# A change to a kernel

A Trainium2 kernel in raw Bass. Each change is traced through the code before it is run; then its result is given, and at the end why.

## The inputs

From the reference program:

~~~python
kernel_name = 'mk_recurrent_d2_jaxref_r8_2af2d1'
~~~

The reference program's inputs, by name, type and shape:

~~~text
L0_attn_x: float32 [8, 512, 128]
L0_attn_Wq: float32 [128, 128]
L0_attn_bq: float32 [128]
L0_attn_Wk: float32 [128, 128]
L0_attn_bk: float32 [128]
L0_attn_Wv: float32 [128, 128]
L0_attn_bv: float32 [128]
L0_attn_Wp: float32 [128, 128]
L0_attn_bp: float32 [128]
L0_ffn_gate_w: float32 [128, 8]
L0_ffn_w_gate: float32 [8, 128, 256]
L0_ffn_w_up: float32 [8, 128, 256]
L0_ffn_w_down: float32 [8, 256, 128]
L0_ffn_ws_gate: float32 [128, 256]
L0_ffn_ws_up: float32 [128, 256]
L0_ffn_ws_down: float32 [256, 128]
L1_attn_Wq: float32 [256, 128]
L1_attn_Wk: float32 [256, 128]
L1_attn_Wv: float32 [128, 128]
L1_attn_Wo: float32 [128, 128]
L1_ffn_cn_w1: float32 [128, 128]
L1_ffn_cn_b1: float32 [128]
L1_ffn_cn_w2: float32 [128, 64]
L1_ffn_cn_b2: float32 [64]
L1_ffn_cn_w3: float32 [64, 32]
L1_ffn_cn_b3: float32 [32]
L1_ffn_cn_w4: float32 [32, 1]
L1_ffn_cn_b4: float32 [1]
L1_ffn_gc_w1: float32 [128, 64]
L1_ffn_gc_b1: float32 [64]
L1_ffn_gc_w2: float32 [64, 32]
L1_ffn_gc_b2: float32 [32]
L1_ffn_gc_w3: float32 [32, 1]
L1_ffn_gc_b3: float32 [1]
L1_ffn_adaptive_range: float32 [1]
~~~

## The kernel

This version passes the check below. Parts that the changes do not touch are left out, as marked.

~~~python
from contextlib import ExitStack
import numpy as np
import concourse.bass as bass
from concourse import mybir
F32 = mybir.dt.float32
BF16 = mybir.dt.bfloat16
F32R = mybir.dt.float32r
U32 = mybir.dt.uint32
I32 = mybir.dt.int32
ALU = mybir.AluOpType
ACT = mybir.ActivationFunctionType
AX_X = mybir.AxisListType.X
P = 128
C = 128
B, T = 8, 512
TT = T // P
NT = B * TT
H, DH = 16, 8
DQ1 = 16
GH = 4
NG = H // GH
STRIP = P // GH
NCOMP = C + H
STEPS = NG * TT
PAIRS = ((0, 0), (0, 1), (1, 0), (1, 1), (0, 2), (2, 0))
KROWS = 96
HALVES = ((0, 0), (0, 1), (1, 0))
HROWS = DH * len(HALVES)
# ... lines 29 to 44 left out
def wait(engine, semaphore, count):
    if isinstance(count, int) and count <= 0:
        return
    engine.wait_ge(semaphore, count)
def shape_constants():
# ... lines 50 to 53 left out
    for g in range(NG):
        for j in range(GH):
            h, at = GH * g + j, STRIP * j + (DH + 1) * (g % 2)
# ... lines 57 to 60 left out
    for j in range(GH):
        for c in range(NG):
            h, at = GH * j + c, STRIP * j + (DH + 1) * (c % 2)
# ... lines 64 to 66 left out
    sign = np.ones((P, 1), np.float32)
# ... lines 68 to 77 left out
def build_program(nc, io):
    with ExitStack() as whole:
        def keep(name, shape, dt=F32):
            return whole.enter_context(nc.sbuf_tensor(name, shape, dt))
        S = {}
        S["bank"] = [whole.enter_context(nc.psum_tensor(f"bank{i}", [P, T], F32)) for i in range(2)]
        S["quad"] = whole.enter_context(nc.psum_tensor("quad", [P, 4, T], F32))
# ... lines 85 to 115 left out
        S["spread"] = [nc.dram_tensor(f"spread{i}", (2, GH, NG, STRIP, T), F32).ap() for i in range(2)]
# ... lines 117 to 121 left out
def attention0(nc, io, S):
    scale = DH ** -0.5
    with ExitStack() as ctx:
        def sb(name, shape, dt=F32):
            return ctx.enter_context(nc.sbuf_tensor("a0_" + name, shape, dt))
        def sem(name):
            return ctx.enter_context(nc.semaphore("a0_" + name))
        full = [sb(f"full{i}", [P, T]) for i in range(2)]
        parts = [sb(f"parts{i}", [P, 2, T], F32R) for i in range(2)]
        qs, ks = ([S[name][i // 2][:, 8 * (i % 2):8 * (i % 2) + 8, :].rearrange("p h t -> p (h t)").bitcast(F32)
# ... lines 132 to 137 left out
        nparts = sb("nparts", [DQ1, 2, P], F32R)
# ... lines 139 to 144 left out
        top, total, inv, lead, top0, top1, norm = (sb(n, [P, NT]) for n in ("top", "total", "inv", "lead", "top0", "top1", "norm"))
        second_w, place = sb("second_w", [P, NT]), sb("place", [P, NT])
        HALF = NT // 2
        before = [sb(f"before{i}", [P, HALF + NT, E]) for i in range(2)]
        used, full_units, first_unit, last_unit = sb("used", [P, E, MOST]), *(sb(n, [P, E]) for n in ("full_units", "first_unit", "last_unit"))
        earlier, passed, expert = sb("earlier", [P, E, E]), sb("passed", [P, ROOM, E - 1]), sb("expert", [P, ROOM])
        slot = [sb(f"slot{k}", [P, NT], I32) for k in range(TOPK)]
        padded, packed = sem("padded"), sem("packed")
        placed, first_in, second_set, second_in = sem("placed"), sem("first_in"), sem("second_set"), sem("second_in")
        w, sign, diff, binary, weights = (probs[:, n, :].rearrange("p (n c) -> p n c", n=4) for n in range(5))
        w1 = probs[:, 5:7, :].rearrange("p n t -> p (n t)").rearrange("p (n c) -> p n c", c=C)
        alpha = sb("alpha", [P, 8])
        biases, laid = sb("biases", [1, 2, C]), sb("laid", [1, 2, C])
        laid_out = sem("laid_out")
        loaded, loaded_vp, loaded1 = sem("wqk_loaded"), sem("wvp_loaded"), sem("w1_loaded")
        ident_in, small = sem("ident_in"), sem("small_loaded")
        signed, summed, meaned, differed = sem("signed"), sem("summed"), sem("meaned"), sem("differed")
        rebuilt, multiplied = sem("rebuilt"), sem("multiplied")
        qk_bias_mm, qk_bias = sem("qk_bias_mm"), sem("qk_bias")
# ... lines 164 to 175 stand in the diff
        n_high = sem("n_high")
        av_mm, o_read = sem("av_mm"), sem("o_read")
        bias_mm, bias_done = sem("bias_mm"), sem("bias_done")
        zeroed, filled = sem("zeroed"), sem("filled")
        rec = sem("rec")
# ... lines 181 to 186 left out
        QUADS = B * NG
        LAST = QUADS * TT
        AHEAD = 8
        STACK = 16 * 2
        WRITES = 16 * 2 * len(HALVES)
        ROWS = 16 * 2 * GH
# ... lines 193 to 195 left out
            return (3, 7) if b == 0 else (9, 11)
        def values_at(b):
            return 11 if b == 0 else 13
        units = []
# ... lines 200 to 205 stand in the diff
                units.append(("gather", s // 16 - 1, GATHER_AT.index(s % 16)))
            if s >= 16 and s % 16 == PROJECT_AT:
                units.append(("proj", s // 16 - 1, 0))
            if s == COUNT_AT:
# ... lines 210 to 221 stand in the diff
            cols += [("s", s, j) for j in range(GH)]
            if t == TURN_AT and b >= 1:
                cols.append(("y", b - 1, 0))
            if t in qk_at(b) and b + LEAD < B:
                cols.append(("qk", b + LEAD, qk_at(b).index(t)))
            if t == values_at(b) and b + 1 < B:
                cols.append(("v", b + 1, 0))
        cols.append(("y", B - 1, 0))
        col_no = {u: n for n, u in enumerate(cols)}
# ... lines 231 to 234 left out
        def tiles(c):
            return slice(TT * c, TT * (c + 1))
        @block.sync
        def _(sp):
            def spread(b, op):
# ... lines 240 to 245 stand in the diff
                wait(sp, written, WRITES * (b + 1))
                if b == 0:
# ... lines 248 to 260 stand in the diff
                          .then_inc(rows_in[quad % 2], 16)
            def load_net(name, source, times):
                dst, a = S["net"][name], io["L1_ffn_" + source]
                for n in range(times):
                    rows = a.shape[0]
                    sp.dma_start(dst[rows * n:rows * (n + 1), :], a).then_inc(S["net_in"], 16)
            def load_bias(k, source, times):
                a = io["L1_ffn_" + source].rearrange("(c o) -> c o", o=1)
                for n in range(times):
                    rows = a.shape[0]
                    sp.dma_start(S["net"]["bias"][rows * n:rows * (n + 1), k:k + 1], a).then_inc(S["net_in"], 16)
# ... lines 272 to 284 left out
            sp.dma_start(S["bp"][:, :], io["L0_attn_bp"].rearrange("(o c) -> o c", o=1).broadcast_to([P, C])).then_inc(small, 16)
            wait(sp, ones_set, 2)
            for spread_ in S["spread"]:
                for op in range(2):
                    sp.dma_start(spread_[op, :, NG - 1].rearrange("r m t -> m r t"), yn[:, :, :].rearrange("p t c -> p (t c)"))\
                      .then_inc(ones_in, 16)
            for c in range(3, B):
                load_x(c)
# ... lines 293 to 301 stand in the diff
                    sp.dma_start(w1[:, 2 * n + k, :], src).then_inc(loaded1, 16)
# ... lines 303 to 308 stand in the diff
                        max_rows(NG * b + 2 + c)
                    if c == 2 and b + LEAD < B:
                        spread(b + LEAD, 0)
                        spread(b + LEAD, 1)
                    if c == 3 and b + LEAD < B:
                        stack(b + LEAD)
# ... lines 315 to 317 left out
            for k, (source, times) in enumerate((("cn_b1", 1), ("cn_b2", 2), ("cn_b3", 4))):
# ... lines 319 to 321 left out
            for k, source in ((3, "cn_b4"), (6, "gc_b3"), (7, "adaptive_range")):
                sp.dma_start(S["net"]["bias"][:, k:k + 1], io["L1_ffn_" + source].rearrange("(o c) -> o c", o=1).broadcast_to([P, 1]))\
                  .then_inc(S["net_in"], 16)
        @block.gpsimd
        def _(pool):
            def split_one(b, op, done):
                f, pt = full[op], parts[op]
                wait(pool, col_free, col_no["qk", b, op] + 1)
                if b >= 1:
                    wait(pool, written, WRITES * b)
# ... lines 332 to 342 stand in the diff
                pool.memset(va[i][:, :, :, :].bitcast(U32), 0).then_inc(zeroed, 1)
                pool.memset(nmax[i][:, :], 0.0)
                pool.memset(before[i][:, 0:HALF, :], 0.0)
                pool.wait_ge(zeroed, i + 1)
                pool.memset(va[i][:, :, 0::2, DH:DH + 1], 1.0)
                pool.memset(va[i][:, :, 1::2, 2 * DH + 1:2 * DH + 2], 1.0).then_inc(filled, 1)
            pool.wait_ge(ident_in, 48)
# ... lines 350 to 361 stand in the diff
                pads = io["shape_constants"][:, CONST_COLS + PAIR_COLS:]
                pool.dma_start(S["sorted"][P * PADS * m:P * PADS * (m + 1), :].rearrange("(p n) c -> p (n c)", p=P), pads).then_inc(padded, 16)
            def pack_weights(n):
                if n < 2:
# ... lines 366 to 372 left out
            def sort_rows(k, t, done):
                pool.indirect_dma_start(S["sorted"], bass.IndirectOffsetOnAxis(ap=slot[k][:, t:t + 1], axis=0),
                                        S["rows"][:, t, :], None).then_inc(done, 16)
# ... lines 376 to 378 left out
            for s in range(LAST):
# ... lines 380 to 389 left out
                if s >= SORT_STEP and k < TOPK:
                    if k == 0 and n == 0:
                        pool.wait_ge(scaled, B)
# ... lines 393 to 395 left out
                    if k == 1 and n == 0:
                        pool.wait_ge(first_in, 16 * NT)
# ... lines 398 to 404 left out
            pool.wait_ge(second_in, 16 * NT)
        @block.tensor
        def _(pe):
            def q_k(b, op):
                n = col_no["qk", b, op]
                wait(pe, col_free, max(n - 2, col_no["x", b, 0] + 1))
                pe.matmul(col_bank(n)[:, :], wT[:, op * C:(op + 1) * C], S["xnT"][:, T * b:T * (b + 1)], start=True, stop=True)\
                  .then_inc(col_mm, 1)
# ... lines 413 to 419 left out
            def gates(h):
                n = col_no["gates", h, 0]
                wait(pe, small, 48)
                wait(pe, col_free, max(n - 2, col_no["x", GH * h + GH - 1, 0] + 1))
                for j in range(GH):
                    c = GH * h + j
                    last = pe.matmul(col_bank(n)[STRIP * j:STRIP * (j + 1), :], S["gate"][:, :], S["xnT"][:, T * c:T * (c + 1)],
                                     start=True, stop=True, skip_group_check=True)
                last.then_inc(col_mm, 1)
            def logits():
                n = row_no["logits", 0, 0]
                wait(pe, row_free, n - 1)
                wait(pe, col_free, col_no["gates", 1, 0] + 1)
# ... lines 433 to 436 left out
            def output_bias():
                wait(pe, small, 48)
                wait(pe, col_free, col_no["w", 1, 0] + 1)
                pe.matmul(S["quad"][:, 2, 0:C], S["bv"][:, 0:1].broadcast_to([C, P]), wT[:, 3 * C:4 * C],
                          start=True, stop=True).then_inc(bias_mm, 1)
            def maxima(m, i):
# ... lines 443 to 449 stand in the diff
                    r = 2 * (1 - i) + k
                    at = slice(STRIP * r, STRIP * r + HROWS)
                    last = pe.matmul(row_slot(n)[:, k, :], qs[b % 4][at, c, qt * P:(qt + 1) * P].bitcast(F32R),
                                     ks[b % 4][at, c, :].bitcast(F32R), start=True, stop=True)
                last.then_inc(row_mm, 1)
            def turn(quad):
                n = row_no["turn", quad, 0]
                wait(pe, row_free, max(n - 1, row_no["max", TT * quad + TT - 1, 1] + 1))
                pe.transpose(row_slot(n)[:, 0, 0:P], nmax[quad % 2][:, :], S["ident"]).then_inc(row_mm, 1)
            def score(s, j):
                n = col_no["s", s, j]
                quad, kt = s // TT, s % TT
                b, c = quad // NG, quad % NG
                if kt == 0 and j == 0:
                    wait(pe, rows_in[quad % 2], ROWS * (quad // 2 + 1))
                wait(pe, col_free, n - 2)
                at = slice(STRIP * j, STRIP * j + HROWS + 2)
                pe.matmul(col_bank(n)[:, :], ks[b % 4][at, c, kt * P:(kt + 1) * P].bitcast(F32R),
                          qs[b % 4][at, c, :].bitcast(F32R), start=True, stop=True).then_inc(col_mm, 1)
            def weigh(s, part):
                b, c, kt = s // 16, s % 16 // TT, s % TT
                if part == 0:
                    wait(pe, col_free, col_no["s", s, GH - 1] + 1)
                    if kt == 0 and c % 2 == 0:
                        wait(pe, o_read, 2 * b + c // 2)
                at = slice(T // 2 * part, T // 2 * (part + 1))
# ... lines 476 to 481 left out
            def gather(b, u):
                n = row_no["gather", b, u]
                wait(pe, row_free, n - 1)
# ... lines 485 to 493 left out
            def turn_y(b):
                n = col_no["y", b, 0]
                wait(pe, col_free, n - 2)
                wait(pe, row_free, row_no["gather", b, 1] + 1)
# ... lines 498 to 500 left out
            def project(b):
                n = row_no["proj", b, 0]
                wait(pe, row_free, n - 1)
# ... lines 504 to 508 left out
            def count():
                n = row_no["count", 0, 0]
                pe.wait_ge(route_step, 18)
                wait(pe, row_free, n - 1)
                chosen = both[:, :, :].rearrange("p t e -> p (t e)")
                pe.matmul(row_slot(n)[:, 0, 0:NT * E], S["tri"], chosen, start=True, stop=True)
                pe.matmul(row_slot(n)[:, 1, 0:NT * E], S["ones"], chosen, start=True, stop=True).then_inc(row_mm, 1)
            def turn_w(k):
                n = col_no["w", k, 0]
                pe.wait_ge(multiplied, k + 1)
# ... lines 519 to 522 left out
            def turn_x(c):
                n = col_no["x", c, 0]
                pe.wait_ge(scaled, c + 1)
                wait(pe, col_free, n - 2)
                for t in range(TT):
                    last = pe.transpose(col_bank(n)[:, t * P:(t + 1) * P], x[:, TT * c + t, :], S["ident"])
                last.then_inc(col_mm, 1)
            def turn_w1(k):
                n = col_no["w1", k, 0]
                pe.wait_ge(loaded1, 16 * 6)
                wait(pe, col_free, n - 2)
                for i in range(4 - 2 * k):
                    last = pe.transpose(col_bank(n)[:, i * P:(i + 1) * P], w1[:, 4 * k + i, :], S["ident"])
                last.then_inc(col_mm, 1)
            pe.wait_ge(ident_in, 48)
            turn_w(0)
            pe.wait_ge(laid_out, 2)
# ... lines 540 to 543 left out
            turn_x(0)
            q_k(0, 0)
            q_k(0, 1)
            turn_x(1)
            turn_w(1)
            q_k(1, 0)
            q_k(1, 1)
# ... lines 551 to 587 stand in the diff
                score(s, 1)
                if s + AHEAD < LAST:
                    maxima(s + AHEAD, 0)
                if s >= 1:
                    weigh(s - 1, 0)
                score(s, 2)
                score(s, 3)
                if s + AHEAD < LAST:
                    maxima(s + AHEAD, 1)
# ... lines 597 to 600 left out
                if t in qk_at(b) and b + LEAD < B:
                    q_k(b + LEAD, qk_at(b).index(t))
# ... lines 603 to 619 left out
        def _(act):
            def read_qk(b, op):
# ... lines 622 to 627 left out
                act.activation(full[op][:, :], col_bank(n)[:, :], ACT.Identity, bias=S["bqk"][:, op:op + 1]).then_inc(col_free, 1)
            def read_v(b):
# ... lines 630 to 635 left out
                act.activation(va[b % 2][:, :, 1::2, DH + 1:2 * DH + 1], got[:, :, 1::2, :], ACT.Copy).then_inc(col_free, 1)
            def exps(s):
                for j in range(GH):
# ... lines 639 to 642 left out
                    act.activation(probs[:, (GH * s + j) % 8, :], col_bank(n)[:, :], ACT.Exp, scale=scale).then_inc(col_free, 1)
            def read_o(b, half):
                wait(act, av_mm, 16 * b + 8 * half + 8)
                if b >= 2 and half == 0:
                    wait(act, row_mm, row_no["gather", b - 2, 1] + 1)
                act.activation(osb[b % 2][:, half, :], av[:, :], ACT.Copy).then_inc(o_read, 1)
            def read_y(b):
                n = col_no["y", b, 0]
                wait(act, col_mm, n + 1)
                if b >= 1:
                    wait(act, row_mm, row_no["proj", b - 1, 0] + 1)
                act.activation(yT[:, :], col_bank(n)[:, :], ACT.Copy).then_inc(col_free, 1)
            def root(c):
                act.wait_ge(varied, c + 1)
                act.activation(std[:, tiles(c)], vare[:, tiles(c)], ACT.Sqrt).then_inc(rooted, 1)
            def store(c):
# ... lines 659 to 664 stand in the diff
                act.activation(by_expert[:, h, :], col_bank(n)[:, :], ACT.Copy).then_inc(col_free, 1)
            act.dma_start(S["x"][:, 0:TT, :], io["L0_attn_x"].rearrange("b (t p) c -> b p t c", p=P)[0]).then_inc(S["x_loaded"][0], 16)
            act.dma_start(w[:, 2, :], io["L0_attn_Wv"]).then_inc(loaded_vp, 16)
            act.dma_start(w[:, 3, :], io["L0_attn_Wp"]).then_inc(loaded_vp, 16)
            act.wait_ge(loaded, 32)
            act.activation(sign[:, 0:2, :], w[:, 0:2, :], ACT.Sign).then_inc(signed, 1)
            act.wait_ge(loaded_vp, 32)
            act.activation(sign[:, 2:4, :], w[:, 2:4, :], ACT.Sign).then_inc(signed, 1)
            root(0)
            n = col_no["w", 0, 0]
            act.wait_ge(col_mm, n + 1)
            for op in range(2):
                last = act.activation(wT[:, op * C:(op + 1) * C].rearrange("p (d c r) -> p r c d", d=DH, c=NG),
                                      col_bank(n)[:, op * C:(op + 1) * C].rearrange("p (r c d) -> p r c d", r=GH, c=NG), ACT.Copy)
            last.then_inc(col_free, 1)
# ... lines 680 to 702 stand in the diff
            read_qk(2, 1)
            for k in range(2):
                n = col_no["w1", k, 0]
                act.wait_ge(col_mm, n + 1)
                act.activation(S["w1T"][:, T * k:T + 2 * P * k], col_bank(n)[:, 0:T - 2 * P * k], ACT.Copy).then_inc(col_free, 1)
            for s in range(LAST):
# ... lines 709 to 726 left out
        def _(dve):
            def measure(c):
                dve.wait_ge(S["x_loaded"][c], 16)
                for t in range(TT * c, TT * (c + 1)):
                    last = dve.bn_stats(out=stats[:, t, :], in_=x[:, t, :])
                last.then_inc(measured, 1)
                dve.wait_ge(measured, c + 1)
                for t in range(TT * c, TT * (c + 1)):
                    last = dve.bn_aggr(out=mean_var[:, t, :], in_=stats[:, t, :])
                last.then_inc(joined, 1)
                dve.wait_ge(joined, c + 1)
                dve.tensor_scalar(vare[:, tiles(c)], mean_var[:, tiles(c), 1], EPS_LN, None, ALU.add).then_inc(varied, 1)
            def invert(c):
                dve.wait_ge(rooted, c + 1)
                dve.reciprocal(rstd[:, tiles(c)], std[:, tiles(c)]).then_inc(inverted, 1)
            def scale(c):
                dve.wait_ge(inverted, c + 1)
                for t in range(TT * c, TT * (c + 1)):
# ... lines 745 to 796 stand in the diff
                quad, qt = m // TT, m % TT
                at = 2 * TT * (1 - i) + qt
                wait(dve, row_mm, n + 1)
                dve.tensor_reduce(nmax[quad % 2][:, at:at + 2 * TT:TT], row_slot(n)[:, :, :], AX_X, ALU.max, negate=True)\
                   .then_inc(row_free, 1)
            def split_max(quad):
                n = row_no["turn", quad, 0]
                wait(dve, row_mm, n + 1)
                if quad >= 1:
                    wait(dve, rows_in[(quad - 1) % 2], ROWS * ((quad - 1) // 2 + 1))
                m = row_slot(n)[0:DQ1, 0, 0:P]
                dve.tensor_copy(nparts[:, 0, :], m).then_inc(n_high, 1)
                wait(dve, n_high, quad + 1)
                dve.tensor_tensor(nparts[:, 1, :], m, nparts[:, 0, :], ALU.subtract).then_inc(row_free, 1)
            def divide(b, u):
                n = row_no["gather", b, u]
# ... lines 813 to 818 left out
                dve.tensor_tensor(yn[:, 2 * u:2 * u + 2, :].rearrange("p k (h d) -> p k h d", d=DH),
                                  m[:, :, 0:C].rearrange("p k (h d) -> p k h d", d=DH),
                                  rden[:, u, :, :, None].broadcast_to([P, 2, H, DH]), ALU.mult).then_inc(row_free, 1)
            def read_s(b):
                n = row_no["proj", b, 0]
                wait(dve, row_mm, n + 1)
                dve.tensor_tensor(S["s"][:, TT * b:TT * (b + 1), :], row_slot(n)[:, 0, :].rearrange("p (t c) -> p t c", t=TT),
                                  S["bp"][:, None, :].broadcast_to([P, TT, C]), ALU.add).then_inc(row_free, 1)
            def over(a):
                return a[:, :, None].broadcast_to([P, NT, E])
            def read_logits():
                n = row_no["logits", 0, 0]
                wait(dve, row_mm, n + 1)
                for h, (done, by) in enumerate(((route_step, 1), (row_free, 1))):
                    dve.tensor_copy(prob[:, HALF * h:HALF * (h + 1), :].rearrange("p (j m) e -> p j m e", j=GH),
                                    row_slot(n)[:, h, :].rearrange("p (m j q) -> p j m q", m=TT, j=GH)[:, :, :, 0:E]).then_inc(done, by)
            rev = S["rev"].rearrange("p (o e) -> p o e", o=1).broadcast_to([P, NT, E])
            def choose(n):
                if n == 2:
                    dve.wait_ge(route_step, 1)
                    wait(dve, row_free, row_no["logits", 0, 0] + 1)
                    dve.tensor_reduce(top[:, :], prob[:, :, :], AX_X, ALU.max).then_inc(route_step, 1)
                elif n == 3:
                    dve.wait_ge(route_step, 2)
                    dve.tensor_tensor(shifted[:, :, :], prob[:, :, :], over(top), ALU.subtract).then_inc(route_step, 1)
                elif n == 4:
                    dve.wait_ge(r_exponents, 1)
                    dve.tensor_reduce(total[:, :], expo[:, :, :], AX_X, ALU.add).then_inc(route_step, 1)
# ... lines 847 to 849 left out
                elif n == 6:
                    dve.wait_ge(route_step, 5)
                    dve.tensor_tensor(prob[:, :, :], expo[:, :, :], over(inv), ALU.mult).then_inc(route_step, 1)
# ... lines 853 to 858 left out
                elif n == 9:
                    dve.wait_ge(route_step, 8)
                    dve.tensor_tensor(expo[:, :, :], mark[:, :, :], rev, ALU.mult).then_inc(route_step, 1)
# ... lines 862 to 867 left out
                elif n == 12:
                    dve.wait_ge(route_step, 11)
                    dve.scalar_tensor_tensor(out=shifted[:, :, :], in0=first_of[:, :, :], scalar=-2.0, in1=prob[:, :, :],
                                             op0=ALU.mult, op1=ALU.add).then_inc(route_step, 1)
# ... lines 872 to 877 left out
                elif n == 15:
                    dve.wait_ge(route_step, 14)
                    dve.tensor_tensor(expo[:, :, :], mark[:, :, :], rev, ALU.mult).then_inc(route_step, 1)
# ... lines 881 to 886 left out
                elif n == 18:
                    dve.wait_ge(route_step, 17)
                    dve.tensor_tensor(both[:, :, :], first_of[:, :, :], second_of[:, :, :], ALU.add).then_inc(route_step, 1)
            def counted():
                n = row_no["count", 0, 0]
                wait(dve, row_mm, n + 1)
                dve.tensor_copy(mark[:, :, :], row_slot(n)[:, 0, 0:NT * E].rearrange("p (t e) -> p t e", e=E)).then_inc(route_step, 1)
                dve.tensor_copy(before[0][:, HALF:, :], row_slot(n)[:, 1, 0:NT * E].rearrange("p (t e) -> p t e", e=E)).then_inc(row_free, 1)
            def add_tiles(n):
                reach, a, z = 1 << n, before[n % 2], before[(n + 1) % 2]
                if n == 0:
                    wait(dve, row_free, row_no["count", 0, 0] + 1)
                    dve.wait_ge(filled, 2)
                dve.wait_ge(route_step, 19 + n)
                dve.tensor_tensor(z[:, HALF:, :], a[:, HALF:, :], a[:, HALF - reach:HALF + NT - reach, :], ALU.add).then_inc(route_step, 1)
            def allot(n):
# ... lines 903 to 908 left out
                elif n == 25:
                    dve.wait_ge(route_step, 25)
                    dve.tensor_reduce(full_units[:, :], used[:, :, :], AX_X, ALU.add).then_inc(route_step, 1)
                elif n == 26:
                    dve.wait_ge(route_step, 26)
                    dve.tensor_tensor(earlier[:, :, :], S["lower"].rearrange("p (e j) -> p e j", e=E),
                                      full_units[:, None, :].broadcast_to([P, E, E]), ALU.mult).then_inc(route_step, 1)
                elif n == 27:
                    dve.wait_ge(route_step, 27)
                    dve.tensor_reduce(first_unit[:, :], earlier[:, :, :], AX_X, ALU.add).then_inc(route_step, 1)
                elif n == 28:
                    dve.wait_ge(route_step, 28)
                    dve.tensor_tensor(last_unit[:, :], first_unit[:, :], full_units[:, :], ALU.add).then_inc(route_step, 1)
                elif n == 29:
                    dve.wait_ge(route_step, 29)
                    dve.tensor_tensor(passed[:, :, :], S["unit_no"].rearrange("p (u o) -> p u o", o=1).broadcast_to([P, ROOM, E - 1]),
                                      last_unit[:, None, 0:E - 1].broadcast_to([P, ROOM, E - 1]), ALU.is_ge).then_inc(route_step, 1)
                elif n == 30:
                    dve.wait_ge(route_step, 30)
                    dve.tensor_reduce(expert[:, :], passed[:, :, :], AX_X, ALU.add).then_inc(route_step, 1)
# ... lines 929 to 931 left out
                elif n == 32:
                    dve.wait_ge(route_step, 32)
                    dve.tensor_tensor(expo[:, :, :], mark[:, :, :], sums[:, HALF - 1:HALF + NT - 1, :], ALU.add).then_inc(route_step, 1)
                elif n == 33:
                    dve.wait_ge(route_step, 33)
                    dve.scalar_tensor_tensor(out=shifted[:, :, :], in0=first_unit[:, None, :].broadcast_to([P, NT, E]), scalar=float(UNIT),
                                             in1=expo[:, :, :], op0=ALU.mult, op1=ALU.add).then_inc(route_step, 1)
            def send(n):
                if n == 34:
                    dve.wait_ge(route_step, 34)
                    dve.tensor_tensor(expo[:, :, :], shifted[:, :, :], first_of[:, :, :], ALU.mult).then_inc(route_step, 1)
                elif n == 35:
                    dve.wait_ge(route_step, 35)
                    dve.tensor_reduce(place[:, :], expo[:, :, :], AX_X, ALU.add).then_inc(route_step, 1)
                elif n == 36:
                    dve.wait_ge(route_step, 36)
                    dve.tensor_scalar(slot[0][:, :], place[:, :], -1.0, None, ALU.add).then_inc(placed, 1)
                    dve.tensor_tensor(norm[:, :], top0[:, :], top1[:, :], ALU.add).then_inc(route_step, 1)
                elif n == 37:
                    dve.wait_ge(route_step, 37)
                    dve.tensor_scalar(total[:, :], norm[:, :], 1e-20, None, ALU.add).then_inc(route_step, 1)
# ... lines 953 to 955 left out
                elif n == 39:
                    dve.wait_ge(route_step, 39)
                    dve.tensor_tensor(S["rows"][:, :, WCOL], top0[:, :], inv[:, :], ALU.mult).then_inc(placed, 1)
                    dve.tensor_tensor(second_w[:, :], top1[:, :], inv[:, :], ALU.mult).then_inc(route_step, 1)
                elif n == 40:
                    dve.wait_ge(route_step, 40)
                    dve.tensor_tensor(expo[:, :, :], shifted[:, :, :], second_of[:, :, :], ALU.mult).then_inc(route_step, 1)
                elif n == 41:
                    dve.wait_ge(route_step, 41)
                    dve.tensor_reduce(place[:, :], expo[:, :, :], AX_X, ALU.add).then_inc(route_step, 1)
                elif n == 42:
                    dve.wait_ge(route_step, 42)
                    dve.wait_ge(placed, 2)
# ... lines 969 to 979 stand in the diff
                    maxima(s + AHEAD, 0)
                if s + AHEAD < LAST:
                    maxima(s + AHEAD, 1)
                if t in GATHER_AT and b >= 1:
# ... lines 984 to 988 left out
                if (s + AHEAD) % TT == 0 and s + AHEAD <= LAST:
                    split_max((s + AHEAD) // TT - 1)
# ... lines 991 to 1003 left out
def moe(nc, io, S):
    SHARED = 2 * B
    ALL = UNITS + SHARED
    NX, NW, NY = 6, 4, 4
    with ExitStack() as ctx:
        def sb(name, shape, dt=F32):
            return ctx.enter_context(nc.sbuf_tensor("m_" + name, shape, dt))
        def sem(name):
            return ctx.enter_context(nc.semaphore("m_" + name))
# ... lines 1013 to 1022 left out
        root = sb("root", [P, 1])
# ... lines 1024 to 1027 left out
        rows_in = [sem(f"rows_in{i}") for i in range(NY)]
# ... lines 1029 to 1042 left out
        def _(sp):
# ... lines 1044 to 1051 left out
            def load_y(c):
                wait(sp, x_done, c - NY + 1)
                for k in range(TOPK):
                    rows = S["outcome"][TOKENS * k + T * c:TOKENS * k + T * (c + 1), :]
                    sp.dma_start(yl[c % NY][:, k, :, :], rows.rearrange("(p t) c -> p t c", t=TT)).then_inc(rows_in[c % NY], 16)
            def load_xl(c):
                sp.dma_start(xl[c % NY][:, :, :], io["L0_attn_x"][c].rearrange("(t p) c -> p t c", p=P)).then_inc(rows_in[c % NY], 16)
# ... lines 1059 to 1081 left out
        def _(pool):
# ... lines 1083 to 1089 left out
            for c in range(B):
                pool.wait_ge(rows_in[c % NY], 48 * (c // NY + 1))
                pool.tensor_tensor(yl[c % NY][:, 0, :, :], yl[c % NY][:, 0, :, :], yl[c % NY][:, 1, :, :], ALU.add).then_inc(paired, 1)
        @block.tensor
        def _(pe):
            def turn(u):
                pe.wait_ge(x_in[u % NX], 16 * (u // NX + 1))
                wait(pe, xt_done, u - 1)
                for k in range(SPAN):
                    last = pe.transpose(S["quad"][:, 2 + u % 2, k * P:(k + 1) * P], xr[u % NX][:, k, 0:C], S["ident"])
                last.then_inc(xt_mm, 1)
# ... lines 1101 to 1169 left out
        def _(dve):
            def multiply(n):
# ... lines 1172 to 1174 left out
                dve.tensor_tensor(hid[n % 2][:, :, :], act_g[n % 2][:, :, :],
                                  S["quad"][:, n % 2, :].rearrange("p (k n) -> p k n", k=CHUNKS), ALU.mult).then_inc(h_done, 1)
# ... lines 1177 to 1193 left out
            def measure(c):
                dve.wait_ge(x_done, c + 1)
                for t in range(TT * c, TT * (c + 1)):
                    last = dve.bn_stats(out=S["stats"][:, t, :], in_=S["x"][:, t, :])
                last.then_inc(measured, 1)
                dve.wait_ge(measured, c + 1)
                for t in range(TT * c, TT * (c + 1)):
                    dve.bn_aggr(out=S["mean_var"][:, t, :], in_=S["stats"][:, t, :])
# ... lines 1202 to 1217 left out
def second_layer(nc, io, S):
    CYCLES = 3
    D2, D3 = C // 2, C // 4
    GROUP = 4
    SLOTS = CYCLES * B // GROUP
    ALL = SLOTS * GROUP
    with ExitStack() as ctx:
        def sb(name, shape, dt=F32):
            return ctx.enter_context(nc.sbuf_tensor("a1_" + name, shape, dt))
        def sem(name):
            return ctx.enter_context(nc.semaphore("a1_" + name))
# ... lines 1229 to 1231 left out
        qs, ks = [q[0:KROWS] for q in S["qs"]], [k[0:KROWS] for k in S["ks"]]
# ... lines 1233 to 1243 left out
        vare, std, rstd = (of_late(NT) for n in range(3))
# ... lines 1245 to 1255 left out
        xnT, mean_var, out, W = S["xnT"], S["mean_var"], S["out"], S["net"]
        bias = W["bias"]
# ... lines 1258 to 1266 left out
        v_mm, v_read, summed = sem("v_mm"), sem("v_read"), sem("summed")
# ... lines 1268 to 1272 left out
        quad, av, misc = S["quad"], S["av"], S["bank"][0]
# ... lines 1274 to 1276 left out
        scaled, turned, stored, averaged = sem("scaled"), sem("turned"), sem("stored"), sem("averaged")
# ... lines 1278 to 1288 left out
        STACK = 16 * 2 * len(PAIRS)
# ... lines 1290 to 1303 left out
        def _(sp):
            def stack(b, par, half, rows=range(len(PAIRS))):
                done = stack_b if half else stack_a
                wait(sp, done, STACK * b)
                wait(sp, split, 4 * b + 2 + 2 * half)
                wait(sp, s_mm, 64 * (b - 2) + 32 * (half + 1))
                heads = slice(8 * half, 8 * half + 8)
                for n in rows:
                    for op, (dst, part) in enumerate(((qs, PAIRS[n][0]), (ks, PAIRS[n][1]))):
                        sp.dma_start(dst[par][DQ1 * n:DQ1 * (n + 1), heads, :], parts[2 * half + op][:, part, :]).then_inc(done, 16)
            def store(b):
                wait(sp, so_out, 16 * b)
                wait(sp, so_done, b + 1)
                sp.dma_start(io["out"][b].rearrange("(t p) c -> p t c", p=P), so[:, :, :]).then_inc(so_out, 16)
# ... lines 1318 to 1325 left out
            for n in range(ALL):
                swap(n)
                if B <= n < B + 2 * len(PAIRS):
                    half, row = divmod(n - B, len(PAIRS))
# ... lines 1330 to 1384 left out
        def _(pe):
            def q_k(b, par, k):
                half, op = k // 2, k % 2
                w = S["wk1T"] if op else S["wq1T"]
                wait(pe, qk_read, 4 * b + k)
                to = S["misc"] if b < 2 else misc2
                pe.matmul(to[:, :], w[:, half * P:(half + 1) * P], S["xnT"][:, T * b:T * (b + 1)], start=True, stop=True).then_inc(qk_mm, 1)
# ... lines 1392 to 1477 left out
            def turn_x(c):
                pe.wait_ge(scaled, c + 1)
                wait(pe, stored, c - 1)
                for t in range(TT):
                    last = pe.transpose(quad[:, 2 + c % 2, t * P:(t + 1) * P], xc[:, TT * c + t, :], S["ident"])
                last.then_inc(turned, 1)
# ... lines 1484 to 1493 left out
            def layer3(k):
                wait(pe, lay[1], 2 * k + 2)
                wait(pe, lay[2], k)
                for i in range(GROUP):
                    at = slice(D2 * (i % 2), D2 * (i % 2 + 1))
# ... lines 1499 to 1501 left out
            def layer4(n):
# ... lines 1503 to 1505 left out
                at = slice(D3 * (n % GROUP), D3 * (n % GROUP + 1))
# ... lines 1507 to 1581 left out
        def _(act):
# ... lines 1583 to 1624 left out
            def store(c):
                act.wait_ge(turned, c + 1)
                act.activation(xnT[:, T * c:T * (c + 1)], quad[:, 2 + c % 2, :], ACT.Copy).then_inc(stored, 1)
# ... lines 1628 to 1709 left out
        def _(dve):
# ... lines 1711 to 1715 left out
            def mask(b, t):
                kt = t % TT
                at = 4 * ((16 * b + t) % 3)
# ... lines 1719 to 1789 left out
            dve.tensor_scalar(half[:, 2:3], bias[:, AR:AR + 1], 0.3, S["sign"], ALU.mult, ALU.mult)
            dve.tensor_scalar(half[:, 3:4], bias[:, AR:AR + 1], 0.7, S["sign"], ALU.mult, ALU.mult)
            dve.tensor_scalar(half[:, 4:5], S["sign"], 0.1, None, ALU.mult).then_inc(g_vec, 1)
# ... lines 1793 to 1830 left out
def kernel(**inputs):
# ... lines 1832 to 1837 left out
    for name, a in arrays.items():
        io[name[3:]] = nc.dram_tensor(name, a.shape, mybir.dt.from_np(a.dtype), kind="ExternalInput").ap()
    io["out"] = nc.dram_tensor("out_0", (B, T, C), F32, kind="ExternalOutput").ap()
# ... lines 1841 to 1843 left out
~~~

## The check

Each version is built for the chip and then run in the instruction-level simulator with its race detector on. The run must end, and the outputs must be finite and agree with the reference within bounds. A version can fail by a data race, a semaphore race, a deadlock, NaN or inf, wrong values, a read of memory that it has not written, or a refusal by the build. The simulator fills memory that was never written with NaN and refuses most reads of bytes that still belong to an earlier tile. The race detector takes semaphore waits and drains, with what follows from them, as order. Queue order serves between TensorE's matmuls and transposes, except in the row-tile case below; on another engine it does not order a compute instruction's write after an earlier compute instruction's read, whatever the distance. It also counts as data races, when nothing orders them, two engines on one PSUM bank and 32-partition quadrant, reads included; two matmuls from different row tiles of one tiling mode into one bank and quadrant; and two Pool instructions in which different Q7 cores both read or both write the same 16 partitions, the cores being counted from each operand's start partition. A wait on an engine's compute instruction covers its earlier compute instructions. Most reads of SBUF or PSUM bytes last written under another tensor's name are refused, padding included.

## Change 1, to the kernel above

~~~diff
--- before.py
+++ after.py
@@ -164,12 +164,12 @@
         ones_set, ones_in = sem("ones_set"), sem("ones_in")
         x, xnT = S["x"], S["xnT"]
         stats, mean_var = S["stats"], S["mean_var"]
-        vare, std, rstd = sb("vare", [P, NT]), sb("std", [P, NT]), sb("rstd", [P, NT])
+        vare, std, rstd, minus = sb("vare", [P, NT]), sb("std", [P, NT]), sb("rstd", [P, NT]), sb("minus", [P, NT])
         measured, joined, varied, rooted = sem("measured"), sem("joined"), sem("varied"), sem("rooted")
-        inverted, scaled = sem("inverted"), sem("scaled")
+        inverted, scaled, offset = sem("inverted"), sem("scaled"), sem("offset")
         written = sem("written")
         high, first_high, split_q, split_k = sem("high"), sem("first_high"), sem("split_q"), sem("split_k")
-        stacked = [sem("stacked0"), sem("stacked1")]
+        stacked, first_quad = [sem("stacked0"), sem("stacked1")], sem("first_quad")
         rows_in = [sem("rows_in0"), sem("rows_in1")]
         row_mm, row_free = sem("row_mm"), sem("row_free")
         col_mm, col_free = sem("col_mm"), sem("col_free")
@@ -200,6 +200,8 @@
         for s in range(-AHEAD, LAST):
             if s + AHEAD < LAST:
                 units.append(("max", s + AHEAD, 0))
+            if s + AHEAD == TT:
+                units.append(("turn", 0, 0))
             if s + AHEAD < LAST:
                 units.append(("max", s + AHEAD, 1))
             if s >= 16 and s % 16 in GATHER_AT:
@@ -210,12 +212,12 @@
                 units.append(("count", 0, 0))
             if s == LOGITS_AT:
                 units.append(("logits", 0, 0))
-            if (s + AHEAD) % TT == 0 and TT <= s + AHEAD <= LAST:
+            if (s + AHEAD) % TT == 0 and TT < s + AHEAD <= LAST:
                 units.append(("turn", (s + AHEAD) // TT - 1, 0))
         units += [("gather", B - 1, 0), ("gather", B - 1, 1), ("proj", B - 1, 0)]
         row_no = {u: n for n, u in enumerate(units)}
         cols = [("w", 0, 0), ("x", 0, 0), ("qk", 0, 0), ("qk", 0, 1), ("x", 1, 0), ("w", 1, 0), ("qk", 1, 0), ("qk", 1, 1), ("v", 0, 0),
-                ("x", 2, 0), ("x", 3, 0), ("x", 4, 0), ("x", 5, 0), ("x", 6, 0), ("x", 7, 0), ("gates", 0, 0), ("gates", 1, 0),
+                *(("x", c, 0) for c in range(2, B)), ("gates", 0, 0), ("gates", 1, 0),
                 ("qk", 2, 0), ("qk", 2, 1), ("w1", 0, 0), ("w1", 1, 0)]
         for s in range(LAST):
             b, t = s // 16, s % 16
@@ -240,6 +242,8 @@
                 wait(sp, (split_q, split_k)[op], b + 1)
                 if op == 0:
                     wait(sp, stacked[b % 2], STACK * (b // 2))
+                    if b == 2:
+                        wait(sp, first_quad, STACK)
                 for n, pair in enumerate(HALVES):
                     sp.dma_start(S["spread"][b % 2][op, :, n].rearrange("r m t -> m r t"), parts[op][:, pair[op], :].bitcast(F32)).then_inc(written, 16)
             def stack(b):
@@ -248,13 +252,15 @@
                     wait(sp, ones_in, 64)
                 if b >= 4:
                     wait(sp, col_mm, col_no["s", 16 * (b - 4) + 15, GH - 1] + 1)
-                for op, dst in enumerate((qs, ks)):
-                    src = S["spread"][b % 2][op].rearrange("r n (d c) t -> (r n d) (c t)", d=DH)
-                    sp.dma_start(dst[b % 4].rearrange("p c t -> p (c t)"), src).then_inc(stacked[b % 2], 16)
+                parts_of = ((slice(0, 1), first_quad), (slice(1, NG), stacked[0])) if b == 0 else ((slice(0, NG), stacked[b % 2]),)
+                for at, done in parts_of:
+                    for op, dst in enumerate((qs, ks)):
+                        src = S["spread"][b % 2][op].rearrange("r n (d c) t -> (r n d) c t", d=DH)
+                        sp.dma_start(dst[b % 4][:, at, :], src[:, at, :]).then_inc(done, 16)
             def max_rows(quad):
                 b, c = quad // NG, quad % NG
                 wait(sp, row_free, row_no["turn", quad, 0] + 1)
-                for i in range(2):
+                for i in range(2 if quad else 1):
                     for j in range(GH):
                         row = STRIP * j + HROWS + i
                         sp.dma_start(qs[b % 4][row:row + 1, c, :], nparts[TT * j:TT * (j + 1), i, :].bitcast(F32))\
@@ -293,9 +299,6 @@
             spread(0, 0)
             spread(0, 1)
             stack(0)
-            spread(1, 0)
-            spread(1, 1)
-            stack(1)
             for n, name in enumerate(("Wq", "Wk")):
                 for k in range(2):
                     src = io["L1_attn_" + name][k * P:(k + 1) * P, :].rearrange("(h d) c -> d h c", d=DQ1)
@@ -303,6 +306,9 @@
             for n, name in enumerate(("Wv", "Wo")):
                 sp.dma_start(w1[:, 4 + n, :], io["L1_attn_" + name]).then_inc(loaded1, 16)
             sp.dma_start(sel[:, :], io["shape_constants"][:, CONST_COLS:CONST_COLS + PAIR_COLS]).then_inc(sel_in, 16)
+            spread(1, 0)
+            spread(1, 1)
+            stack(1)
             for b in range(-1, B):
                 for c in range(NG):
                     if 0 <= NG * b + 2 + c < QUADS:
@@ -332,11 +338,17 @@
                 pool.tensor_copy(pt[:, 0, :], f[:, :]).then_inc(high, 1)
                 wait(pool, high, 2 * b + op if b else 1)
                 pool.tensor_tensor(pt[:, 1, :], f[:, :], pt[:, 0, :], ALU.subtract).then_inc(done, 1)
-            def scale(c):
-                wait(pool, inverted, c + 1)
-                for t in range(TT * c, TT * (c + 1)):
-                    last = pool.tensor_scalar(x[:, t, :], x[:, t, :], mean_var[:, t, 0:1], rstd[:, t:t + 1], ALU.subtract, ALU.mult)
-                last.then_inc(scaled, 1)
+            def binarise_rest():
+                two = slice(2, 4)
+                pool.wait_ge(signed, 2)
+                pool.wait_ge(loaded_vp, 32)
+                pool.tensor_tensor(diff[:, two, :], sign[:, two, :], w[:, two, :], ALU.subtract).then_inc(laid_out, 1)
+                pool.wait_ge(laid_out, 3)
+                pool.tensor_tensor(binary[:, two, :], w[:, two, :], diff[:, two, :], ALU.add).then_inc(laid_out, 1)
+                pool.wait_ge(laid_out, 4)
+                pool.wait_ge(meaned, 2)
+                pool.tensor_tensor(weights[:, two, :], binary[:, two, :], alpha[:, 6:8, None].broadcast_to([P, 2, C]), ALU.mult)\
+                    .then_inc(multiplied, 1)
             pool.memset(S["gate"][:, :], 0.0).then_inc(ones_set, 1)
             pool.memset(yn[:, :, :], 1.0).then_inc(ones_set, 1)
             for i in range(2):
@@ -350,12 +362,10 @@
             for op in range(2):
                 pool.tensor_copy(laid[:, op, :].rearrange("o (d c r) -> o r c d", d=DH, c=NG),
                                  biases[:, op, :].rearrange("o (r c d) -> o r c d", r=GH, c=NG)).then_inc(laid_out, 1)
+            binarise_rest()
             split_one(0, 0, split_q)
-            scale(3)
             split_one(1, 0, split_q)
             split_one(1, 1, split_k)
-            for c in range(4, B):
-                scale(c)
             split_one(2, 0, split_q)
             split_one(2, 1, split_k)
             def lay_pads(m):
@@ -443,7 +453,9 @@
                 n = row_no["max", m, i]
                 quad, qt = m // TT, m % TT
                 b, c = quad // NG, quad % NG
-                if m % 16 == 0 and i == 0:
+                if m == 0 and i == 0:
+                    wait(pe, first_quad, STACK)
+                if (m == TT or (m % 16 == 0 and m > 0)) and i == 0:
                     wait(pe, stacked[b % 2], STACK * (b // 2 + 1))
                 wait(pe, row_free, n - 1)
                 for k in range(2):
@@ -551,37 +563,29 @@
             values(0)
             output_bias()
             turn_x(2)
+            turn_x(3)
+            turn_x(4)
             pe.wait_ge(qk_bias, 1)
             pe.wait_ge(bias_done, 1)
             for s in range(-AHEAD, 0):
                 maxima(s + AHEAD, 0)
-                if s == -8:
-                    turn_x(3)
-                if s == -7:
-                    turn_x(5)
-                if s == -6:
-                    turn_x(7)
-                if s == -5:
+                if s + AHEAD == TT:
+                    turn(0)
+                if s == -3:
                     gates(1)
+                if s == -1:
+                    q_k(2, 1)
+                maxima(s + AHEAD, 1)
+                if s in (-8, -7, -6):
+                    turn_x(s + 13)
                 if s == -4:
-                    q_k(2, 1)
-                if s == -3:
-                    turn_w1(1)
-                maxima(s + AHEAD, 1)
+                    gates(0)
+                if s == -2:
+                    q_k(2, 0)
                 if s == LOGITS_AT:
                     logits()
-                if s + AHEAD == TT:
-                    turn(0)
-                if s == -8:
-                    turn_x(4)
-                if s == -7:
-                    turn_x(6)
-                if s == -6:
-                    gates(0)
-                if s == -5:
-                    q_k(2, 0)
-                if s == -4:
-                    turn_w1(0)
+            turn_w1(0)
+            turn_w1(1)
             for s in range(LAST):
                 b, t = s // 16, s % 16
                 score(s, 0)
@@ -659,6 +663,11 @@
                 n = col_no["x", c, 0]
                 wait(act, col_mm, n + 1)
                 act.activation(xnT[:, T * c:T * (c + 1)], col_bank(n)[:, :], ACT.Copy).then_inc(col_free, 1)
+            def normalise(c):
+                wait(act, offset, c - 2)
+                for t in range(TT * c, TT * (c + 1)):
+                    last = act.activation(x[:, t, :], x[:, t, :], ACT.Identity, bias=minus[:, t:t + 1], scale=rstd[:, t:t + 1])
+                last.then_inc(scaled, 1)
             def store_gates(h):
                 n = col_no["gates", h, 0]
                 wait(act, col_mm, n + 1)
@@ -680,23 +689,31 @@
             store(0)
             root(1)
             read_qk(0, 0)
+            root(2)
             read_qk(0, 1)
             store(1)
             n = col_no["w", 1, 0]
             act.wait_ge(col_mm, n + 1)
             act.activation(wT[:, 2 * C:4 * C], col_bank(n)[:, 0:2 * C], ACT.Copy).then_inc(col_free, 1)
-            root(2)
             root(3)
             read_qk(1, 0)
+            normalise(3)
             read_qk(1, 1)
             act.wait_ge(filled, 1)
             read_v(0)
             root(4)
             store(2)
+            normalise(4)
             for c in range(5, B):
                 root(c)
-            for c in range(3, B):
-                store(c)
+                store(c - 2)
+                normalise(c)
+            store(B - 2)
+            store(B - 1)
+            wait(act, row_free, row_no["turn", 0, 0] + 1)
+            for j in range(GH):
+                row = STRIP * j + HROWS + 1
+                act.dma_start(qs[0][row:row + 1, 0, :], nparts[TT * j:TT * (j + 1), 1, :].bitcast(F32)).then_inc(rows_in[0], 16)
             store_gates(0)
             store_gates(1)
             read_qk(2, 0)
@@ -745,52 +762,57 @@
                     last = dve.tensor_scalar(x[:, t, :], x[:, t, :], mean_var[:, t, 0:1], rstd[:, t:t + 1],
                                              ALU.subtract, ALU.mult)
                 last.then_inc(scaled, 1)
-            def binarise(k):
-                two = slice(2 * k, 2 * k + 2)
-                dve.wait_ge(signed, k + 1)
+            def lay_offset(c):
+                dve.wait_ge(inverted, c + 1)
+                dve.scalar_tensor_tensor(out=minus[:, tiles(c)], in0=mean_var[:, tiles(c), 0], scalar=-1.0, in1=rstd[:, tiles(c)],
+                                         op0=ALU.mult, op1=ALU.mult).then_inc(offset, 1)
+            def binarise():
+                two = slice(0, 2)
+                dve.wait_ge(signed, 1)
                 dve.tensor_tensor(diff[:, two, :], sign[:, two, :], w[:, two, :], ALU.subtract).then_inc(differed, 1)
-                dve.wait_ge(summed, k + 1)
-                dve.tensor_scalar(alpha[:, 4 + 2 * k:6 + 2 * k], alpha[:, two], 1.0 / C, None, ALU.mult).then_inc(meaned, 1)
-                dve.wait_ge(differed, k + 1)
+                dve.wait_ge(summed, 1)
+                dve.tensor_scalar(alpha[:, 4:6], alpha[:, two], 1.0 / C, None, ALU.mult).then_inc(meaned, 1)
+                dve.wait_ge(differed, 1)
                 dve.tensor_tensor(binary[:, two, :], w[:, two, :], diff[:, two, :], ALU.add).then_inc(rebuilt, 1)
-                dve.wait_ge(rebuilt, k + 1)
-                dve.wait_ge(meaned, k + 1)
-                dve.tensor_tensor(weights[:, two, :], binary[:, two, :], alpha[:, 4 + 2 * k:6 + 2 * k, None].broadcast_to([P, 2, C]), ALU.mult)\
+                dve.wait_ge(rebuilt, 1)
+                dve.wait_ge(meaned, 1)
+                dve.tensor_tensor(weights[:, two, :], binary[:, two, :], alpha[:, 4:6, None].broadcast_to([P, 2, C]), ALU.mult)\
                    .then_inc(multiplied, 1)
             dve.wait_ge(loaded, 32)
             dve.tensor_reduce(alpha[:, 0:2], w[:, 0:2, :], AX_X, ALU.add, apply_absolute_value=True).then_inc(summed, 1)
-            binarise(0)
+            binarise()
             measure(0)
             dve.wait_ge(loaded_vp, 32)
             dve.tensor_reduce(alpha[:, 2:4], w[:, 2:4, :], AX_X, ALU.add, apply_absolute_value=True).then_inc(summed, 1)
+            dve.wait_ge(summed, 2)
+            dve.tensor_scalar(alpha[:, 6:8], alpha[:, 2:4], 1.0 / C, None, ALU.mult).then_inc(meaned, 1)
             invert(0)
             scale(0)
             dve.wait_ge(qk_bias_mm, 1)
             dve.tensor_copy(S["bqk"][:, :], S["quad"][:, 3, 0:2]).then_inc(qk_bias, 1)
             measure(1)
-            binarise(1)
             invert(1)
             scale(1)
             measure(2)
+            invert(2)
+            scale(2)
             n = col_no["qk", 0, 1]
             wait(dve, col_free, n + 1)
             dve.tensor_copy(parts[1][:, 0, :], full[1][:, :]).then_inc(first_high, 1)
             dve.wait_ge(first_high, 1)
             dve.tensor_tensor(parts[1][:, 1, :], full[1][:, :], parts[1][:, 0, :], ALU.subtract).then_inc(split_k, 1)
-            invert(2)
-            scale(2)
             measure(3)
             measure(4)
             invert(3)
-            measure(5)
-            invert(4)
-            measure(6)
-            invert(5)
-            measure(7)
-            invert(6)
+            lay_offset(3)
+            for c in range(5, B):
+                measure(c)
+                invert(c - 1)
+                lay_offset(c - 1)
             dve.wait_ge(bias_mm, 1)
             dve.tensor_tensor(S["bp"][:, :], S["quad"][:, 2, 0:C], S["bp"][:, :], ALU.add).then_inc(bias_done, 1)
-            invert(7)
+            invert(B - 1)
+            lay_offset(B - 1)
             dve.wait_ge(filled, 2)
             def maxima(m, i):
                 n = row_no["max", m, i]
@@ -969,11 +991,11 @@
                     dve.tensor_scalar(slot[1][:, :], place[:, :], -1.0, None, ALU.add).then_inc(placed, 1)
             for s in range(-AHEAD, 0):
                 maxima(s + AHEAD, 0)
+                if s + AHEAD == TT:
+                    split_max(0)
                 maxima(s + AHEAD, 1)
                 if s == LOGITS_AT:
                     read_logits()
-                if s + AHEAD == TT:
-                    split_max(0)
             for s in range(LAST):
                 b, t = s // 16, s % 16
                 if s + AHEAD < LAST:
~~~

### Trace

1. Hunks in order.
- Setup: adds the `minus` tile (32 fp32 per partition) and the semaphores `offset` and `first_quad`.
- `units`: `("turn", 0, 0)` moves between the two maxima of m = 4. `cols` only has its x range rewritten.
- `spread(2, 0)` also waits on `first_quad`; `stack(0)` splits into c = 0 and c = 1..3; `max_rows(0)` issues only row i = 0.
- SP: `spread(1, *)` and `stack(1)` follow the w1 and `sel` loads.
- Pool: loses `scale(3..7)` and gains `binarise_rest`.
- PE: the `maxima` waits and the prelude order change.
- ACT: gains `normalise`, moved roots and stores, and four DMAs to `qs[0]`.
- DVE: gains `lay_offset`, loses `binarise(1)`, moves `scale(2)`; `split_max(0)` moves between the maxima of m = 4.

2. Does the column order agree between PE, ACT and `cols`? Indices: w0=0, x0=1, qk00=2, qk01=3, x1=4, w1=5, qk10=6, qk11=7, v=8, x2..x7=9..14, gates 15 and 16, qk2 17 and 18, the w1 pair 19 and 20. PE issues x2, x3, x4, then x5, x6, x7 after s = -8, -7, -6 (`turn_x(s + 13)`), `gates(0)` at -4, `gates(1)` at -3, `q_k(2,0)` at -2, `q_k(2,1)` at -1, then `turn_w1(0)` and `turn_w1(1)`. ACT reads v0, store 2, then in its loop stores 3, 4, 5, then 6, 7, the gates, qk2 and w1. All three lists agree.

3. Row order: the maxima of m = 0..3 are units 0..7, (4,0) is 8, turn 0 is 9, (4,1) is 10. PE issues `maxima(4,0)`, `turn(0)`, `maxima(4,1)`; DVE consumes them alike. `turn(0)` waits for `row_free` at max(8, 8) = 8, so `nmax[0]` is complete and unit 7, the previous unit of that slot by the n - 1 waits, has been read. `maxima(4,0)` writes `nmax[1]`, not the tile being turned. Later turns use `TT < s + AHEAD`, so turn 1 comes at s = 0 and nothing is doubled.

4. Logits: `logits()` waits for `col_free` of `gates(1)`, now issued at s = -3 rather than -5. The value of `LOGITS_AT` is in a left-out line. At -5 or -4 PE would wait on its own later matmul. Since `read_logits` sits in the prelude loop, the value is negative; -3, -2 and -1 all work. The printed lines do not settle this, so it stays a risk, not a finding.

5. Prelude deadlock, walked by hand.
- ACT `root(2)` now precedes `read_qk(0,1)`. It needs DVE `measure(2)`, which follows `scale(1)` and the `bqk` copy; those need only root(1) and PE's bias matmul. DVE's wait for qk01 comes after `scale(2)`. No cycle.
- `turn_x(3)` needs `scaled` 4: `normalise(3)` needs `offset` 1, from `lay_offset(3)` after `invert(3)`, which needs `root(3)`, earlier on ACT.
- `turn_x(4)` needs `normalise(4)` and `offset` 2. DVE gives that in its c = 5 trip after `root(4)`, which precedes `normalise(4)`.
- PE then waits for `bias_done`. DVE reaches it after `invert(6)`, needing `root(6)`. ACT gets there after store(3) and `normalise(5)`, neither needing later PE work.
- In the c = 7 trip ACT runs `root(7)` before `store(5)`, so DVE's `invert(7)` finishes and DVE can serve maxima. `store(5)` needs `turn_x(5)` after the maxima of m = 0, which use free row slots.
- x6 needs `normalise(6)`, already done; x7 needs `normalise(7)`, right after `store(5)`. Stores 6 and 7 follow. The ACT wait for turn 0 is met by s = -4, before PE needs ACT's gate reads. The chain closes.

6. Is `scaled` mixed between engines? DVE gives 3, ACT gives 5. ACT's first increment waits on `offset` ≥ 1, a DVE instruction after `scale(2)`. The count therefore rises in order, and `turn_x(c)` at c + 1 covers its own tiles.

7. `normalise` data: `minus` and `rstd` are written by DVE; `offset` at c - 2 is 1 for c = 3 and 5 for c = 7, matching the five calls. The in-place write to `x` follows bn_stats on DVE, covered by the same wait. Bias and scale are [P,1] operands, which the Trainium skill's ScalarE page allows. x·rstd - mean·rstd is the same normalisation. `lay_offset` reads `mean_var` after `joined` was waited on and `rstd` after `inverted`.

8. Pool `binarise_rest`: `laid_out` reaches 2 from the copies, 3 from `diff`, 4 from `binary`, each waited for by value before the dependent Pool read. That respects the skill's GPSIMD warning that consecutive Pool instructions do not order the Q7 cores. PE's wait at 2 is met by the two earlier instructions of the same engine. `alpha[:, 6:8]` comes from DVE, covered by `meaned` 2. Can Pool's `multiplied` satisfy `turn_w(0)`? It follows `meaned` 2, issued on DVE after `binarise()`'s own multiply, so no. All operands are SBUF.

9. Later reuse: `w`, `sign`, `diff`, `binary` and `weights` alias `probs[0..4]`, w1 `probs[5..6]`. Pool's last access runs through `multiplied` to PE `turn_w(1)` and then to ACT's `col_mm` wait, ahead of any `exps`. ACT also waits for the w1 transposes before its LAST loop.

10. `stack(0)`: merging (r n d) is regular, as d steps NG·T, with 8·4T = STRIP·T. Each half issues two DMAs, so `first_quad` = 32 and `stacked[0]` = 32 = STACK. `maxima` waits `first_quad` at m = 0, `stacked[0]` ≥ 32 at m = 4, `stacked[1]` ≥ 32 at m = 16 and `stacked[0]` ≥ 64 at m = 32. Can stack 2 fill the m = 4 wait? SP waited for both 32s in `spread(2,0)` first. `score` comes after these maxima on PE.

11. ACT's DMAs to `qs[0]` row HROWS + 1, c = 0: the stack writes ones there first. ACT waits for `row_free` 10, which follows `split_max(0)`, `turn(0)` and `maxima(0,0)` after `first_quad` 32. The write is ordered. SP gives 4·16 and ACT 4·16, total 128 = ROWS. `split_max(1)` waits for 128 before overwriting `nparts`, and quad 2's increments come only after turn 2. `score(0,0)` waits for the same 128.

12. SP move: `spread(1)` needs `split_q` 2 and `split_k` 2. Pool's splits need `written` 96, from `spread(0)`, earlier on SP. `split_one(2, *)` needs `written` 192, reached before `max_rows`. The `high` counts are unchanged.

13. Weighing: no race, no cycle and no missing write in the printed lines. The riskiest new access is ACT's DMA into `qs[0]`, closed by `wait(act, row_free, row_no["turn", 0, 0] + 1)` together with `wait(pe, first_quad, STACK)`. The one open point is `LOGITS_AT`, which could give a deadlock. The forecast is a pass.

Verdict before the run: it passes the check (chance of passing: 82 in 100).

### Result

The version passed the check. It also gave the right result on a Trainium2 chip.

## Why change 1 passed

A near version failed with a semaphore race:

~~~text
SemaphoreRace: Pool (I-510) increments semaphore 124:a0_differed from 1 to 2 and is not ordered after DVE (I-5688)'s wait for it >= 1, which can be met by DVE (I-5684) (incremented it to 1) and also by this update: on hardware the wait may pass after either.
~~~

From that version to this one:

~~~diff
--- before.py
+++ after.py
@@ -343,8 +343,8 @@
                 pool.wait_ge(signed, 2)
                 pool.wait_ge(loaded_vp, 32)
-                pool.tensor_tensor(diff[:, two, :], sign[:, two, :], w[:, two, :], ALU.subtract).then_inc(differed, 1)
-                pool.wait_ge(differed, 2)
-                pool.tensor_tensor(binary[:, two, :], w[:, two, :], diff[:, two, :], ALU.add).then_inc(rebuilt, 1)
-                pool.wait_ge(rebuilt, 2)
+                pool.tensor_tensor(diff[:, two, :], sign[:, two, :], w[:, two, :], ALU.subtract).then_inc(laid_out, 1)
+                pool.wait_ge(laid_out, 3)
+                pool.tensor_tensor(binary[:, two, :], w[:, two, :], diff[:, two, :], ALU.add).then_inc(laid_out, 1)
+                pool.wait_ge(laid_out, 4)
                 pool.wait_ge(meaned, 2)
                 pool.tensor_tensor(weights[:, two, :], binary[:, two, :], alpha[:, 6:8, None].broadcast_to([P, 2, C]), ALU.mult)\
~~~

The place most easily broken is the binarisation now split over two engines: DVE keeps weights 0 and 1, Pool takes 2 and 3 in `binarise_rest`. Pool's three dependent instructions need a semaphore between each pair.

In the near version Pool incremented `differed`, on which DVE's `binarise` also waits at 1. The message names the pair: Pool's update took `a0_differed` from 1 to 2 and was not ordered after DVE's wait for >= 1, so either engine's increment could meet that wait. In `binarise_rest` Pool waits only for `signed` 2 and `loaded_vp` 32 before it, and neither follows DVE's wait or the DVE increment that it counts.

The hunk shown moves both Pool increments to `laid_out`. Its counts 1 and 2 come from Pool's own bias copies, then `diff` gives 3 and `binary` 4, with Pool waiting for each. PE's `pe.wait_ge(laid_out, 2)` stays sound: the increments to 3 and 4 come only after Pool's two copies, so they cannot stand in for a copy.

`multiplied` is still shared, but `pool.wait_ge(meaned, 2)` orders Pool's increment behind DVE's second `meaned`, issued after `binarise()`. The deciding rule, that a wait must not be open to different unordered increments, comes from the message.

The trace in hindsight. Step 8 decided it: it counted `laid_out` 1 to 4 on Pool, tested PE's wait at 2, and asked whether Pool's `multiplied` could stand in for DVE's. It did not remark that DVE alone now increments `differed` and `rebuilt`. Step 6 applied the same test to `scaled`, now given by DVE and ACT. Step 4 rested on the left-out value of `LOGITS_AT`; the pass settles that it causes no deadlock in the simulator, and the right result on the chip agrees. Step 2's v read was partly in left-out lines too; the w1 reads are printed.

To carry over. When part of a chain moves to a second engine, check every semaphore it increments: if either engine's increment could meet a wait on it, order the new increment after that wait, or after the increment that the wait is for, as `multiplied` is here, or wait for the total, as for `rows_in[0]`, or use a semaphore whose counts stay with one engine.
